# A change to a kernel

A Trainium2 kernel in raw Bass. Each change is traced through the code before it is run; then its result is given, and at the end why.

## The inputs

The reference program's inputs, by name, type and shape:

~~~text
x: float32 [12500, 256]
src: int32 [200000]
dst: int32 [200000]
edge_weight: float32 [200000]
L0_gnn_W: float32 [2, 4, 256, 32]
L0_gnn_b: float32 [2, 4, 32]
L0_gnn_att: float32 [1, 4, 64]
L0_gnn_scale: float32 [2, 4, 32]
L0_gnn_offset: float32 [2, 4, 32]
L1_gnn_W_msg: float32 [512, 256]
L1_gnn_b_msg: float32 [256]
L1_gnn_W_upd: float32 [512, 256]
L1_gnn_b_upd: float32 [256]
L1_gnn_gamma: float32 [256]
L1_gnn_beta: float32 [256]
~~~

## The kernel

This version passes the check below. Parts that the changes do not touch are left out, as marked.

~~~python
import concourse.bass as bass
from concourse import mybir
from contextlib import ExitStack
f32 = mybir.dt.float32
i32 = mybir.dt.int32
bf16 = mybir.dt.bfloat16
ALU = mybir.AluOpType
ACT = mybir.ActivationFunctionType
AX = mybir.AxisListType
N = 12500
E = 200000
NT = 98
# ... lines 13 to 17 left out
NS = 1664
NG = NS // 4
NC = 13
NB = 100
LANES = 125
# ... lines 23 to 28 left out
C_ID, C_IO, C_LT, C_PID, C_STEP, C_DUMP = 0, 128, 256, 384, 385, 398
# ... lines 30 to 51 left out
TABS = [(kind, c0, min(c0 + 4, NC)) for kind in range(2) for c0 in range(0, NC, 4)]
SHARED = {"b_" + n: ("d_" + n, NP) for n in ("hs", "me", "mm", "rc", "rv", "s2", "sc", "sq", "var", "x", "xc", "z")}
SHARED.update({"d_xt" + g: ("a_xt" + g, 16 * (13 if g == "0" else 12)) for g in "0123"})
SHARED.update({"g_" + n: ("d_" + m, NP) for n, m in (("re", "re"), ("at", "lk"), ("tr", "u"))})
SHARED.update({"g_" + n: ("a_" + m, NP) for n, m in (("gm", "gm"), ("ag", "re"), ("xb", "lk"))})
SHARED.update({"g_" + n: ("d_" + m, 2 * NP) for n, m in (("mm", "mm"), ("sq", "sq"), ("add", "x"), ("r1", "rc"), ("v1", "var"))})
# ... lines 58 to 64 stand in the diff
    if isinstance(v, int):
        if v > 0:
            e.wait_ge(sem, v)
    else:
# ... lines 69 to 89 left out
def uses(i, g, d, u):
    return i + ((g - d) // u + 1)
# ... lines 92 to 97 left out
def gnn(nc, x, xT, src, dst, srcB, dstB, ewB, dst0, W0, b0, att, scale, offset, Wm, bm, Wu, bu, gam, bet, cst, out):
    ctx = ExitStack()
    with ctx:
        def sb(name, shape, dt=f32):
            return ctx.enter_context(nc.sbuf_tensor(name, shape, dt))
        sems = {}
        def S(name):
            name = SHARED[name][0] if name in SHARED else name
            if name not in sems:
                sems[name] = ctx.enter_context(nc.semaphore("q_" + name))
            return sems[name]
        def base(name):
            return SHARED[name][1] if name in SHARED else 0
        def waitn(e, name, v):
            if not isinstance(v, int) or v > 0:
                e.wait_ge(S(name), v + base(name))
        def dram(name, shape, dt=f32):
            return nc.dram_tensor(name, shape, dt).ap()
        srcT = dram("d_src", (CROWS, 128), i32)
        dstT = dram("d_dst", (CROWS, 128), i32)
        d_tile = dram("d_tile", (NC, 128), i32)
# ... lines 119 to 124 left out
        d_xp = dram("d_xp", (NROW, 256))
        d_x1 = dram("d_x1", (NROW, 256))
        d_p = dram("d_p", (NROW, 256))
        d_q = dram("d_q", (NROW, 256))
# ... lines 129 to 135 stand in the diff
        trowE = sb("trowE", [1, NS], i32)
        zer = sb("zer", [128, 256])
        flg = sb("flg", [128, 1], i32)
        ident = c[:, C_ID:C_ID + 128]
        iota = c[:, C_IO:C_IO + 128]
        ltri = c[:, C_LT:C_LT + 128]
        ones = sb("ones", [128, 128])
        onesb = sb("onesb", [3, 128], bf16)
        b3 = sb("b3", [3, 3, 256], bf16)
        w0 = sb("w0", [128, 2, 256])
        attb = sb("attb", [128, 256])
# ... lines 147 to 154 stand in the diff
            at = [start]
            def take(*shape):
                n = 1
                for s in shape:
                    n *= s
                v = buf[:, at[0]:at[0] + n]
                at[0] += n
                assert at[0] <= buf.shape[1], at[0]
                if len(shape) == 1:
                    return v
                names = "abcd"[:len(shape)]
                return v.rearrange(f"p ({' '.join(names)}) -> p {' '.join(names)}",
                                   **{k: s for k, s in zip(names, shape)})
            return take
        PS = [ctx.enter_context(nc.psum_tensor(f"ps{i}", [128, 512], f32)) for i in range(8)]
        s_const, s_w, s_pad, s_tab, s_dl = (S(n) for n in ("const", "w", "pad", "tab", "dl"))
        s_A = S("A")
        s_Ap, s_At, s_tl = (S(n) for n in ("Ap", "At", "tl"))
        s_gate = {q.engine: S(f"gate{n}") for n, q in enumerate((nc.gpsimd, nc.vector, nc.scalar, nc.sync))}
        def go(e):
# ... lines 175 to 180 stand in the diff
            return v.rearrange("p (a b) -> p a b", b=n)
        take = carve(big[:, :, :].rearrange("p a b -> p (a b)"))
        dst_i = take(1600).bitcast(i32)
        nxt_i = take(1600).bitcast(i32)
        row_i = take(1600).bitcast(i32)
# ... lines 186 to 196 left out
        take = carve(flat, 8000 + 3456 + 2 * NC * 128)
# ... lines 198 to 203 left out
        take = carve(flat)
# ... lines 205 to 211 left out
        EV = [take(5 * CAP + 1) for _ in range(2)]
        TK = [take(2 * CAP) for _ in range(2)]
        REC = [take(2 * CAP) for _ in range(4)]
# ... lines 215 to 218 left out
        take = carve(A)
        padi = take(128).bitcast(i32)
        cnt = take(100)
        before = take(100)
        diag = take(100)
        thr, first, rows, part, lower, flag, wide = (take(1) for _ in range(7))
        ri = take(1).bitcast(i32)
        st, fi, la, ne, bA, bB, dC = (take(100) for _ in range(7))
        st_i, fi_i, la_i, le_i = (take(100).bitcast(i32) for _ in range(4))
        tS, cS, tfl = (take(NC) for _ in range(3))
        cI, tI = (take(NC).bitcast(i32) for _ in range(2))
        dbi = take(100).bitcast(i32)
        dbase = take(100)
        run, lim, tl, cm, ncnt, nrow, ovA, ov = (take(1) for _ in range(8))
        offi = [take(1).bitcast(i32) for _ in range(4)]
        nci = take(1).bitcast(i32)
        nri = take(1).bitcast(i32)
        dg, nsr, fsl = (take(100) for _ in range(3))
        tSe, cSe, tfe = (take(NC) for _ in range(3))
        cIe, tIe = (take(NC).bitcast(i32) for _ in range(2))
        top = 128 + 100 * 19 + 8 + 8 + 6 + NC * 10
        take = carve(A, top)
# ... lines 241 to 243 left out
        srB = take(1600).bitcast(i32)
        dsB = take(1600).bitcast(i32)
        wB = take(1600)
        take = carve(A, top)
        gR = take(NC, 256)
        wi = take(NS).bitcast(i32)
        sli = take(NS).bitcast(i32)
        gE = take(NC * NT).rearrange("p (a b) -> p a b", a=NC)
        hE = take(NC * NT).rearrange("p (a b) -> p a b", a=NC)
        take = carve(A)
        OH = [take(4, 128) for _ in range(2)]
# ... lines 255 to 266 stand in the diff
        XT1 = [take(4, 128) for _ in range(2)]
        PQ = [take(2, 512) for _ in range(2)]
        YB = take(2, 128)
# ... lines 270 to 274 left out
        take = carve(A)
        OH1 = [take(4, 128) for _ in range(4)]
# ... lines 277 to 280 left out
        take = carve(tabE[:, :, :, :].rearrange("p a b c -> p (a b c)"))
        X2 = [take(2, 256) for _ in range(4)]
        take = carve(A)
# ... lines 284 to 291 left out
        GM, BB = attb[:, :], scb[:, :]
        take = carve(big[:, :, :].rearrange("p a b -> p (a b)"))
        uS = take(1600).bitcast(i32)
        uD = take(1600).bitcast(i32)
        uW = take(1600)
        ukf, uct, ufl, udk, uwc = (take(1) for _ in range(5))
        uki, uk2, uix = (take(1).bitcast(i32) for _ in range(3))
# ... lines 299 to 304 left out
        v6 = take(4).bitcast(i32)
        def pair(t, j):
            return t[bass.ds(j * 256, 256), :].rearrange("(b p) c -> p b c", p=128)
        def sm(g, a, n):
            return small[:, g % 4, a:a + n]
        def bc2(ap):
            return ap.unsqueeze(1).to_broadcast([128, 2, ap.shape[1]])
        hb = [128, 2, 4, 32]
        b4 = [128, 4, 128]
        def h4(ap):
# ... lines 315 to 322 stand in the diff
        def stored_b(e):
            for h, n in ((0, 25), (1, 24)):
                e.wait_ge(S(f"b_s1{h}"), 16 * n)
# ... lines 326 to 332 left out
        def _(e):
# ... lines 334 to 346 left out
            for t, q in ((srcT, zer[:, 0:128].bitcast(i32)), (dstT, padi)):
                e.dma_start(t[1562:1563, 64:128], q[0:1, 0:64]).then_inc(s_tab, 16)
                e.dma_start(t[1563:1664, :], q[0:101, :]).then_inc(s_tab, 16)
            e.dma_start(rows_l[0:14 * 128, :].rearrange("(b p) c -> p b c", p=128),
                        zer[:, :].unsqueeze(1).to_broadcast([128, 14, 256])).then_inc(S("s_lz"), 16)
# ... lines 352 to 364 left out
            e.dma_start(scb[:, :], scale.rearrange("(a o) h d -> a (o h d)", a=1).to_broadcast([128, 256])).then_inc(s_w, 16)
# ... lines 366 to 394 left out
            def load2(j, g, i):
                if not done(j + 2, NP):
                    loadt("d", XT0B, j + 2, g + 2)
                if not done(j, NP):
                    waitn(e, f"d_st{g}", 16 * uses(i, g, 4, 4))
# ... lines 400 to 404 left out
                if not done(j, NP, 3):
                    waitn(e, "d_x", j - 2)
# ... lines 407 to 410 left out
            e.wait_ge(S("e_d"), NG)
# ... lines 412 to 429 left out
            def loadq(j, g, i):
# ... lines 431 to 433 left out
                for k, t in enumerate(ts):
                    e.dma_start(Q1[g % 2][:, k, :], d_q[bass.ds(t * 128, 128), :]).then_inc(S(f"f_q{g}"), 16)
# ... lines 436 to 458 left out
        def _(e):
# ... lines 460 to 463 left out
            e.indirect_dma_start(out=row_i[0:NT + 1, :], out_offset=None, in_=dst.rearrange("(p c) -> p c", p=125),
                                 in_offset=bass.IndirectOffsetOnAxis(ap=ri[0:NT + 1, :], axis=0)).then_inc(S("Ar"), 16)
            e.wait_ge(s_tab, 16 * 8)
            e.wait_ge(s_A, A_CHUNK)
            for k, (t, d) in enumerate(((dstT, gD.bitcast(i32)), (srcT, gS.bitcast(i32)))):
                for cc in range(NC):
                    e.indirect_dma_start(out=d[:, cc, :], out_offset=None, in_=t,
                                         in_offset=bass.IndirectOffsetOnAxis(ap=cI[:, cc:cc + 1], axis=0)).then_inc(S(f"Ag{k}"), 16)
# ... lines 472 to 474 left out
            def sort(j, g, i, a):
                h = g % 2
                if not done(j, NB):
# ... lines 478 to 480 left out
                    e.tensor_tensor(EQ[h][0:LANES], t[:, 0:COLS - 1].unsqueeze(1).to_broadcast(b15),
                                    t.unsqueeze(2).to_broadcast(b15), ALU.subtract).then_inc(S("s_e0"), 1)
                    waitn(e, "s_e0", j + 1)
                    e.tensor_tensor(EQ[h][0:LANES], EQ[h][0:LANES], msk[0:LANES], ALU.add).then_inc(S("s_e1"), 1)
                if not done(j, NB, 3):
                    q = 1 - h
                    ev, tk, rec = EV[q][0:NT], TK[q][0:NT], REC[(g - 3) % 4][0:NT]
                    waitn(e, "s_ev", j - 2)
                    e.tensor_tensor(tk, ev[:, 0:2 * CAP], ev[:, 2 * CAP:4 * CAP], ALU.add).then_inc(S("s_k0"), 1)
                    e.tensor_scalar(offi[(g - 3) % 4][0:NT, :], run[0:NT, :], lim[0:NT, :], None, ALU.min).then_inc(S("s_k1"), 1)
                    e.tensor_scalar(cm[0:NT, :], cm[0:NT, :], ev[:, 5 * CAP:5 * CAP + 1], None, ALU.max).then_inc(S("s_k1"), 1)
                    waitn(e, "s_k1", (j - 3) * 3 + 1)
                    e.tensor_tensor(run[0:NT, :], run[0:NT, :], ev[:, 5 * CAP:5 * CAP + 1], ALU.add).then_inc(S("s_k1"), 1)
                    waitn(e, "s_k0", j - 2)
                    both = rec.rearrange("p (r k) -> p r k", k=2)
                    e.tensor_tensor(both[:, :, 1], tk[:, CAP:2 * CAP], ev[:, 4 * CAP:5 * CAP], ALU.add).then_inc(S("s_k2"), 1)
                    e.tensor_tensor(both[:, :, 0], tk[:, 0:CAP], dbase[0:NT, bass.ds(j - 3, 1)].to_broadcast([NT, CAP]), ALU.add)\
# ... lines 498 to 501 left out
                    e.indirect_dma_start(out=runs_l, out_offset=bass.IndirectOffsetOnAxis(ap=offi[(g - 3) % 4][0:NT, :], axis=1),
                                         in_=rec, in_offset=None).then_inc(S("s_sc"), 16)
                if a:
                    waitn(e, "a_re", j + 1)
                    waitn(e, "a_lk", j + 1)
                    e.tensor_tensor(h4(TS[g % 4][:, :, 128:256]), h4(TS[g % 4][:, :, 0:128]),
                                    bh(sm(g, 16, 8)).unsqueeze(3).to_broadcast(hb), ALU.mult).then_inc(S("a_gm"), 1)
# ... lines 509 to 513 left out
            for cc in range(NC):
                e.indirect_dma_start(out=gR[:, cc, :], out_offset=None, in_=rows_l,
                                     in_offset=bass.IndirectOffsetOnAxis(ap=cIe[:, cc:cc + 1], axis=0)).then_inc(S("tg"), 16)
            e.wait_ge(S("tb"), T_DONE)
# ... lines 518 to 527 stand in the diff
                    q = (g - 1) % 4
                    waitn(e, f"b_in{q}", 16 * uses(i, g, 1, 4))
                    e.tensor_tensor(X1[q], X1[q], bc2(ofb[:, :]), ALU.add).then_inc(S("b_xo"), 1)
                    waitn(e, "b_v", j)
                    e.tensor_copy(big[:, bass.ds(2 * j - 2, 2), :], zer[:, :].unsqueeze(1).to_broadcast([128, 2, 256])).then_inc(S("f_z"), 1)
            drive(e, NP + 1, 4, dense1, tail=2)
# ... lines 534 to 543 stand in the diff
            def sums(j, g, i):
                if not done(j, NP):
                    waitn(e, "g_tr", j - 1)
                    e.tensor_copy(AG[g % 2], big[:, bass.ds(2 * j, 2), :]).then_inc(S("g_ag"), 1)
                if not done(j, NP, 1):
                    q = (g - 1) % 4
                    waitn(e, f"g_in{q}", 16 * uses(i, g, 1, 4))
                    waitn(e, "g_add", j - 4)
                    e.tensor_tensor(XB[q], X2[q], bc2(BB), ALU.add).then_inc(S("g_xb"), 1)
# ... lines 553 to 555 left out
            def slow():
# ... lines 557 to 561 left out
                e.dma_start(scb[:, :], scale.rearrange("(a o) h d -> a (o h d)", a=1).to_broadcast([128, 256])).then_inc(S("u_l"), 16)
                def clear(j, g, i):
                    for a in (acc0, acc1):
                        e.dma_start(a[bass.ds(j * 128, 128), :], zer[:, :]).then_inc(S("u_z"), 16)
                looped(e, NT + 1, clear)
                e.wait_ge(S("u_z"), 32 * (NT + 1))
                def edges(name, tables, acc):
                    def one(j, g, i):
                        waitn(e, name + "v", j * U_EDGE[name] + U_KEYS[name])
                        go(e)
                        for t, k, o in tables:
                            e.indirect_dma_start(out=o[0:LANES, :], out_offset=None, in_=t,
                                                 in_offset=bass.IndirectOffsetOnAxis(ap=k[0:LANES, :], axis=0)).then_inc(S(name + "g"), 16)
                        waitn(e, name + "v", j * U_EDGE[name] + U_EDGE[name])
                        go(e)
                        e.indirect_dma_start(out=acc, out_offset=bass.IndirectOffsetOnAxis(ap=uix[0:LANES, :], axis=0),
                                             in_=uO[0:LANES, :], in_offset=None, compute_op=ALU.add).then_inc(S(name + "s"), 16)
# ... lines 579 to 581 left out
                def middle(j, g, i):
# ... lines 583 to 585 left out
                    e.dma_start(vA, acc0[bass.ds(j * 128, 128), :]).then_inc(S("u_m"), 16)
                    e.dma_start(vX, d_xp[bass.ds(j * 128, 128), :]).then_inc(S("u_m"), 16)
                    waitn(e, "umv", j * U_MID + U_X1)
                    go(e)
                    e.dma_start(d_x1[bass.ds(j * 128, 128), :], vN).then_inc(S("u_s"), 16)
                    waitn(e, "umv", j * U_MID + U_MID)
                    go(e)
                    e.dma_start(d_p[bass.ds(j * 128, 128), :], vPQ[:, 0:256]).then_inc(S("u_s"), 16)
                    e.dma_start(d_q[bass.ds(j * 128, 128), :], vPQ[:, 256:512]).then_inc(S("u_s"), 16)
# ... lines 595 to 599 left out
                def final(j, g, i):
# ... lines 601 to 603 left out
                    e.dma_start(vA, acc1[bass.ds(j * 128, 128), :]).then_inc(S("u_m"), 16)
                    e.dma_start(vX, d_x1[bass.ds(j * 128, 128), :]).then_inc(S("u_m"), 16)
# ... lines 606 to 609 left out
                    else:
                        e.dma_start(out[bass.ds(j * 128, 128), :], vN).then_inc(S("u_o"), 16)
                looped(e, NT, final, tail=1)
                e.wait_ge(S("u_o"), 16 * NT)
            unsorted(e, "pool_u", slow)
        @block.scalar
        def _(e):
# ... lines 617 to 624 stand in the diff
                    waitn(e, "s_e1", j + 1)
                    e.activation(EQ[h][0:LANES], EQ[h][0:LANES], ACT.Square).then_inc(S("s_e2"), 1)
                    waitn(e, "s_e2", j + 1)
                    e.activation(EQ[h][0:LANES], EQ[h][0:LANES], ACT.Relu, scale=-1.0, bias=1.0).then_inc(S("s_eq"), 1)
                    waitn(e, "s_L", j + 1)
                    waitn(e, "s_pr", j - 1)
                    e.activation(LB[h][0:LANES, :], PS[h][0:LANES, 0:NT], ACT.Copy).then_inc(S("s_lb"), 1)
                if a:
                    waitn(e, f"a_ts{g}", 16 * uses(i, g, 4, 4))
                    waitn(e, "a_mm", j + 1)
                    e.activation(TS[g % 4][:, :, 0:128], q2(PS[6 + h][:, 0:256]), ACT.Relu).then_inc(S("a_re"), 1)
                if not done(j, NB, 2):
# ... lines 637 to 639 left out
                    e.activation(EV[h][0:NT, :], PS[4 + h][0:NT, 0:5 * CAP + 1], ACT.Copy).then_inc(S("s_ev"), 1)
            sorting(e, sort)
            e.wait_ge(S("s_sc"), 16 * NB)
            for t0 in range(0, NT, 14):
                e.activation(big[:, t0:t0 + 14, :], zer[:, :].unsqueeze(1).to_broadcast([128, 14, 256]), ACT.Copy).then_inc(S("e_z"), 1)
            for n, (kind, c0, c1) in enumerate(TABS):
                e.wait_ge(S("tp"), n + 2)
                v = PS[n % 2][:, 0:(c1 - c0) * 128]
                if kind == 0:
                    e.activation(wi[:, c0 * 128:c1 * 128], v, ACT.Copy).then_inc(S("ta"), 1)
                else:
                    e.activation(tabE[:, c0 * 32:c1 * 32, 1, :], v.rearrange("p (a b) -> p a b", b=4), ACT.Copy).then_inc(S("ta"), 1)
            def own(j, g, i):
                h = g % 2
                def square():
                    waitn(e, "d_rv", j - 2)
# ... lines 656 to 678 stand in the diff
                    for k in range(4):
                        a = e.activation(GB[q][:, k, :], GB[q][:, k, :], ACT.Copy, scale=tabE[:, j - 1, 1, k:k + 1])
                    a.then_inc(S("e_sw"), 1)
            drive(e, NG // 8, 4, merged(own, edge0), tail=4)
            edge0(NG, 0, NG // 4)
            e.wait_ge(S("e_acc"), 4 * NG)
            for g in range(4):
                e.wait_ge(S(f"d_st{g}"), 16 * (13 if g == 0 else 12))
            def densb(j, g, i):
                h = g % 2
                if not done(j, NP, 2):
                    waitn(e, "b_var", j - 1)
                    e.activation(sm(g - 2, 64, 8), sm(g - 2, 56, 8), ACT.Sqrt).then_inc(S("b_sq"), 1)
                if not done(j, NP, 3):
                    waitn(e, "b_v2", j - 2)
                    e.activation(sm(g - 3, 100, 2), sm(g - 3, 98, 2), ACT.Sqrt).then_inc(S("b_sr"), 1)
                if not done(j, NP, 1):
                    waitn(e, "b_rv", j - 2)
                    waitn(e, "b_xc", j)
                    e.activation(SQ1[1 - h], XC1[1 - h], ACT.Square).then_inc(S("b_s2"), 1)
                if not done(j, NP, 4):
                    waitn(e, "b_tr", j - 3)
                    e.activation(XT1[h], q4(PS[h][:, :]), ACT.Copy).then_inc(S("b_xt"), 1)
                if not done(j, NP, 5):
                    waitn(e, f"b_s3{1 - h}", 32 * uses2(i, g, 7))
                    waitn(e, "b_mm", j - 4)
                    for b in range(2):
                        e.activation(PQ[1 - h][:, b, :], PS[2 + 2 * (1 - h) + b][:, :], ACT.Copy).then_inc(S("b_pq"), 1)
                if not done(j, NP, 3):
                    waitn(e, f"b_s1{1 - h}", 16 * uses2(i, g, 5))
                    waitn(e, "b_tr", j - 4)
                    waitn(e, "b_rn", j - 2)
                    for b in range(2):
                        e.activation(XN[1 - h][:, b, :], X1[(g - 3) % 4][:, b, :], ACT.Identity,
# ... lines 713 to 728 stand in the diff
                    e.activation(OT1[g % 2], q4(PS[g % 2][:, :]), ACT.Copy).then_inc(S("f_ot"), 1)
                if not done(j, NG, 1):
                    waitn(e, "f_m", 2 * j)
                    e.activation(M1[(g - 1) % 2], M1[(g - 1) % 2], ACT.Relu).then_inc(S("f_re"), 1)
            drive(e, NG + 1, 4, edge1, tail=5)
            waitn(e, "f_acc", 4 * NG)
            def densg(j, g, i):
                h = g % 2
                if not done(j, NP, 3):
                    waitn(e, "g_v1", j - 2)
                    e.activation(sm(g - 3, 100, 2), sm(g - 3, 98, 2), ACT.Sqrt).then_inc(S("g_sq"), 1)
                if not done(j, NP, 1):
                    waitn(e, "g_mm", j - 2)
                    waitn(e, "g_tr", j)
                    e.activation(XT2[1 - h], q4(PS[5 - h][:, :]), ACT.Copy)
                    e.activation(AT[1 - h], q4(PS[1 - h][:, :]), ACT.Copy).then_inc(S("g_at"), 1)
                if not done(j, NP, 4):
                    waitn(e, "g_v2", j - 3)
                    e.activation(sm(g - 4, 50, 2), sm(g - 4, 48, 2), ACT.Sqrt).then_inc(S("g_sr"), 1)
                if not done(j, NP, 2):
                    waitn(e, "g_n1", 2 * (j - 3))
                    waitn(e, "g_mm", j - 1)
                    e.activation(H2[h], q2(PS[2 + h][:, :]), ACT.Relu).then_inc(S("g_re"), 1)
                if not done(j, NP, 3):
                    waitn(e, "g_n2", 2 * (j - 4))
                    waitn(e, "g_rn", j - 2)
                    for b in range(2):
                        e.activation(N2[1 - h][:, b, :], H2[1 - h][:, b, :], ACT.Identity,
                                     bias=sm(g - 3, 104 + b, 1), scale=sm(g - 3, 102 + b, 1)).then_inc(S("g_n1"), 1)
                if not done(j, NP, 4):
                    waitn(e, f"g_st{h}", 16 * uses2(i, g, 6))
                    waitn(e, "g_rm", j - 3)
                    for b in range(2):
                        e.activation(O2[h][:, b, :], N2[h][:, b, :], ACT.Identity,
                                     bias=sm(g - 4, 54 + b, 1), scale=sm(g - 4, 52 + b, 1)).then_inc(S("g_n2"), 1)
            drive(e, NP + 4, 4, densg, head=2, tail=5)
        @block.tensor
        def _(e):
# ... lines 767 to 773 left out
            for n, (kind, c0, c1) in enumerate(TABS):
                if c0 == 0:
                    e.wait_ge(s_A, (A_LOC, A_LOC + 1)[kind])
                wait(e, s_At, n - 1)
# ... lines 778 to 782 left out
            def bias(o, n):
                return e.matmul(o, onesb[0:3, :], b3[0:3, n, :], start=False, stop=True)
            def half(o, t, b, c0, n):
                for k in range(2):
                    e.matmul(o, t[:, k, b * 128:(b + 1) * 128], w0[:, k, c0:c0 + 128], start=(k == 0), stop=False)
                return e.matmul(o, onesb[0:3, :], b3[0:3, 0, c0:c0 + 128], start=False, stop=True)
            e.wait_ge(S("s_prep"), S_PREP)
            e.wait_ge(s_At, len(TABS))
            def sort(j, g, i, a):
# ... lines 792 to 810 left out
                if a:
                    waitn(e, "a_re", j - 1)
                    waitn(e, f"a_xt{g}", 16 * uses(i, g, 0, 4))
                    for b in range(2):
                        m = half(PS[6 + h][:, b * 128:(b + 1) * 128], XT0[g], b, 128, 0)
# ... lines 816 to 828 left out
            for n, (kind, c0, c1) in enumerate(TABS):
                wait(e, S("ta"), n - 1)
                for cc in range(c0, c1):
                    m = e.transpose(PS[n % 2][:, (cc - c0) * 128:(cc - c0 + 1) * 128],
                                    gR[:, cc, :].rearrange("p (r k) -> p k r", k=2)[:, kind, :], ident)
                m.then_inc(S("tp"), 1)
# ... lines 835 to 844 stand in the diff
                if not done(j, NG, 1):
                    q = (g - 1) % 2
                    waitn(e, "e_acc", 4 * (j - 2))
                    waitn(e, "e_oh", j)
                    waitn(e, "e_sw", j)
                    for k in range(4):
                        m = e.matmul(PS[4 + 2 * q + k // 2][:, (k % 2) * 256:(k % 2) * 256 + 256],
                                     OH[q][:, k, :], GB[(g - 1) % 4][:, k, :], start=True, stop=True)
                    m.then_inc(S("e_d"), 1)
            drive(e, NG // 8, 4, merged(own, edge0), tail=4)
            edge0(NG, 0, NG // 4)
            def densb(j, g, i):
                h = g % 2
                if not done(j, NP, 4):
                    waitn(e, "b_pq", 2 * (j - 5))
                    waitn(e, "b_xt", j - 3)
                    for b in range(2):
# ... lines 862 to 864 left out
                        m = bias(o[:, 0:256], 1)
# ... lines 866 to 877 left out
            def edge1(j, g, i):
                if not done(j, NG):
                    waitn(e, "f_ot", j - 1)
                    waitn(e, "f_oh", j + 1)
# ... lines 882 to 884 left out
                if not done(j, NG, 3):
# ... lines 886 to 891 left out
                    m.then_inc(S("f_ag"), 1)
                if not done(j, NG, 1):
# ... lines 894 to 896 left out
                    waitn(e, f"f_q{(g - 1) % 4}", 64 * uses(i, g, 1, 4))
# ... lines 898 to 903 left out
            def densg(j, g, i):
                h = g % 2
                if not done(j, NP):
                    waitn(e, "g_at", j - 1)
                    waitn(e, "g_ag", j + 1)
                    waitn(e, f"g_in{g}", 16 * uses(i, g, 0, 4))
# ... lines 910 to 931 left out
            def slow():
# ... lines 933 to 943 left out
                def middle(j, g, i):
# ... lines 945 to 951 left out
                    bias(PS[3][:, 0:256], 1).then_inc(S("ump"), 1)
# ... lines 953 to 955 left out
                def final(j, g, i):
# ... lines 957 to 965 left out
                    bias(PS[5][:, 0:256], 2).then_inc(S("ufp"), 1)
# ... lines 967 to 969 left out
        def _(e):
# ... lines 971 to 1086 left out
            def sort(j, g, i, a):
                h = g % 2
                if not done(j, NB):
                    waitn(e, "s_O", j - 3)
                    b49 = [LANES, COLS, NT // 2, 2]
                    e.tensor_tensor(twos(ohs(OHS[g][L])), iotaB[L, 0:NT].rearrange("p (n t) -> p n t", t=2).unsqueeze(1).to_broadcast(b49),
                                    tfp[L, bass.ds(j * COLS, COLS), :].unsqueeze(2).to_broadcast(b49), ALU.is_equal).then_inc(S("s_oh"), 1)
                if not done(j, NB, 1):
                    waitn(e, "s_F", j - 2)
                    waitn(e, "s_lb", j)
                    e.tensor_tensor(PR[1 - h][L], ohs(OHS[(g - 1) % 4][L]),
                                    LB[1 - h][L, :].unsqueeze(1).to_broadcast([LANES, COLS, NT]), ALU.mult).then_inc(S("s_pr"), 1)
                if a:
# ... lines 1100 to 1102 left out
                    e.tensor_tensor(UN, f, bc2(attb[:, 128:256]), ALU.mult).then_inc(S("a_u"), 1)
# ... lines 1104 to 1116 left out
                if a:
                    waitn(e, "a_u", j + 1)
                    e.tensor_reduce(bh(sm(g, 0, 8)), h4(UN), AX.X, ALU.add).then_inc(S("a_ar"), 1)
# ... lines 1120 to 1157 left out
            T1(e.tensor_tensor(gE[:, :, 0:NT - 1], a[:, 0:NT - 1].unsqueeze(1).to_broadcast(b13),
                               c[:, C_STEP:C_STEP + NC].unsqueeze(2).to_broadcast(b13), ALU.is_le))
            T1(e.tensor_tensor(hE[:, :, 0:NT - 1], gE[:, :, 0:NT - 1], dC[:, 0:NT - 1].unsqueeze(1).to_broadcast(b13), ALU.mult))
            T1(e.tensor_reduce(tSe, gE[:, :, 0:NT - 1], AX.X, ALU.add))
            T1(e.tensor_copy(tIe, tSe))
            assert m[0] == T_TILE
            T1(e.tensor_reduce(cSe, hE[:, :, 0:NT - 1], AX.X, ALU.add))
# ... lines 1165 to 1171 left out
            T1(e.tensor_scalar(tabD[:, :, :], wi.rearrange("p (a b) -> p a b", b=4), float(NROW - 1), None, ALU.min))
            assert m[0] == T_DONE
            def own(j, g, i):
# ... lines 1175 to 1219 stand in the diff
                p0, p1, p2 = (not done(j, NP, k) for k in range(3))
                return [[deviation] * p2, [scaled] * p2, [added] * p2, [attention] * p0, [attention_sum] * p0 + [squares] * p1,
# ... lines 1222 to 1227 stand in the diff
                if p2:
                    e.load(regs, trowE[0:1, bass.ds(j * 4 - 8, 4)])
# ... lines 1230 to 1236 stand in the diff
                        waitn(e, "e_acc", (j - 2) * 4 + k)
                        e.tensor_tensor(big[:, ts[k], :], big[:, ts[k], :],
                                        PS[4 + 2 * (g % 2) + k // 2][:, (k % 2) * 256:(k % 2) * 256 + 256], ALU.add)\
                         .then_inc(S("e_acc"), 1)
            drive(e, NG // 8, 4, merged(own, edge0), tail=4)
            for j in (NG, NG + 1):
                edge0(j, j % 4, j // 4)
            e.wait_ge(S("e_acc"), 4 * NG)
            for g in range(4):
                e.wait_ge(S(f"d_st{g}"), 16 * (13 if g == 0 else 12))
            def densb(j, g, i):
                h = g % 2
                p0, p1, p2, p3 = (not done(j, NP, k) for k in (0, 1, 2, 3))
                if p3:
                    waitn(e, "b_sr", j - 2)
                    e.reciprocal(sm(g - 3, 102, 2), sm(g - 3, 100, 2)).then_inc(S("b_r2"), 1)
                if p0:
                    waitn(e, "b_v", j)
                    e.tensor_tensor(h4(YB), h4(big[:, bass.ds(2 * j, 2), 0:128]), ats[:, bass.ds(2 * j, 2), :].unsqueeze(3).to_broadcast(hb), ALU.mult)\
# ... lines 1256 to 1260 left out
                if p1:
                    waitn(e, "b_s2", j)
                    e.tensor_reduce(bh(sm(g - 1, 48, 8)), h4(SQ1[1 - h]), AX.X, ALU.add).then_inc(S("b_rv"), 1)
# ... lines 1264 to 1266 left out
                if p2:
                    waitn(e, "b_sq", j - 1)
                    e.reciprocal(sm(g - 2, 72, 8), sm(g - 2, 64, 8)).then_inc(S("b_rc"), 1)
                if p0:
                    waitn(e, "b_xc", j)
                    waitn(e, "b_y", j + 1)
                    e.tensor_tensor(VV, YB, big[:, bass.ds(2 * j, 2), 128:256], ALU.add).then_inc(S("b_v"), 1)
                if p2:
                    waitn(e, "b_rc", j - 1)
                    e.tensor_tensor(h4(Z1), h4(XC1[h]), bh(sm(g - 2, 72, 8)).unsqueeze(3).to_broadcast(hb), ALU.mult)\
                     .then_inc(S("b_z"), 1)
                if p0:
                    waitn(e, "b_v", j + 1)
                    e.tensor_reduce(bh(sm(g, 32, 8)), h4(VV), AX.X, ALU.add).then_inc(S("b_hs"), 1)
                if p2:
                    waitn(e, "b_z", j - 1)
                    e.tensor_tensor(Z2, Z1, bc2(scb[:, 128:256]), ALU.mult).then_inc(S("b_sc"), 1)
# ... lines 1284 to 1291 left out
                if p0:
                    waitn(e, "b_me", j + 1)
                    e.tensor_tensor(h4(XC1[h]), h4(VV), bh(sm(g, 40, 8)).unsqueeze(3).to_broadcast(hb), ALU.subtract)\
# ... lines 1295 to 1303 left out
                    waitn(e, "b_ag", 2 * (j - 1))
                    e.tensor_scalar(sm(g - 2, 98, 2), sm(g - 2, 92, 4).rearrange("p (b t) -> p b t", t=2)[:, :, 1], 1e-5, None, ALU.add)\
                     .then_inc(S("b_v2"), 1)
# ... lines 1307 to 1318 stand in the diff
                    e.load(regs, trow[0:1, bass.ds(j * 4 - 16, 4)])
                    ts = [e.snap(r, min_val=0, max_val=NT - 1) for r in regs]
                    waitn(e, "f_ag", j - 3)
# ... lines 1322 to 1327 left out
                def message(h):
                    if p1:
                        p = (g - 1) % 2
                        if h == 0:
                            waitn(e, "f_ag", j - 2)
                            waitn(e, "f_qe", j)
                            waitn(e, f"f_g{(g - 1) % 4}", 64 * uses(i, g, 1, 4))
                        e.tensor_tensor(M1[p][:, 2 * h:2 * h + 2, :], G1[(g - 1) % 4][:, 2 * h:2 * h + 2, :],
# ... lines 1336 to 1343 stand in the diff
            waitn(e, "f_acc", 4 * NG)
            e.wait_ge(s_w, 16 * 16)
            def densg(j, g, i):
                h = g % 2
# ... lines 1348 to 1362 left out
                def factors(p, lag, mv, sq, rc, rn, names):
                    if p:
                        waitn(e, names[0], j - lag + 1)
                        e.reciprocal(sm(g - lag, rc, 2), sm(g - lag, sq, 2)).then_inc(S(names[1]), 1)
# ... lines 1367 to 1374 left out
                if p3:
                    waitn(e, "g_n1", 2 * (j - 2))
                    n2 = N2[1 - h]
                    e.tensor_tensor(n2, n2, bc2(GM), ALU.mult).then_inc(S("g_gm"), 1)
# ... lines 1379 to 1539 left out
~~~

## The check

Each version is built for the chip and then run in the instruction-level simulator with its race detector on. The run must end, and the outputs must be finite and agree with the reference within bounds. A version can fail by a data race, a semaphore race, a deadlock, NaN or inf, wrong values, a read of memory that it has not written, or a refusal by the build. The simulator fills memory that was never written with NaN and refuses most reads of bytes that still belong to an earlier tile.

## Change 1, to the kernel above

~~~diff
--- before.py
+++ after.py
@@ -58,7 +58,7 @@
 SHARED.update({"g_" + n: ("b_" + n, NP) for n in ("rn", "sr", "r2", "v2")})
 SHARED.update({"g_" + n: ("b_" + m, 2 * NP) for n, m in (("n1", "nm"), ("b1", "bn"), ("a1", "ag"))})
 SHARED.update({"f_" + n: ("s_" + m, NB) for n, m in (("oh", "oh"), ("m", "pr"), ("acc", "rk"), ("tr", "L"), ("ag", "F"), ("qe", "O"),
-                                                     ("ot", "lb"), ("re", "ev"), ("win", "e2"), ("ix", "eq"))})
+                                                     ("ot", "lb"), ("re", "ev"), ("sq", "e2"))})
 SHARED.update({"b_y": ("s_or", NB), "b_v": ("s_pay", NB), "b_xo": ("s_e0", NB)})
 SHARED.update({"ump": ("u0p", 2 * 1600), "u1p": ("e_d", NG), "ufp": ("tp", 1 + len(TABS)), "umv": ("tb", T_DONE), "u_w": ("u_l", 96)})
 def wait(e, sem, v):
@@ -129,7 +129,8 @@
         big = sb("big", [128, NT, 256])
         tabE = sb("tabE", [128, NG, 2, 4])
         tabD = sb("tabD", [128, NG, 4], i32)
-        tabF = sb("tabF", [128, NG, 2, 4])
+        tabN = sb("tabN", [128, NG, 4])
+        tabS = sb("tabS", [128, NG, 4], i32)
         c = sb("cstb", [128, CW])
         ats = sb("ats", [128, NT, 4])
         trow = sb("trow", [1, NS], i32)
@@ -147,8 +148,6 @@
         scb = sb("scb", [128, 256])
         ofb = sb("ofb", [128, 256])
         A = sb("arena", [128, AW])
-        win = sb("win", [128, 4, 2, 4])
-        idx = sb("idx", [128, 4, 4], i32)
         small = sb("small", [128, 4, 112])
         wm = sb("wm", [128, 2, 512])
         def carve(buf, start=0):
@@ -175,6 +174,8 @@
             gate(e, s_gate[e.engine])
         def q4(ap):
             return ap.rearrange("p (a b) -> p a b", a=4)
+        def q2(ap):
+            return ap.rearrange("p (a b) -> p a b", a=2)
         def b16(v):
             return v.bitcast(bf16)
         def grid(v, n):
@@ -255,12 +256,13 @@
         GB = [take(4, 256) for _ in range(4)]
         XT0B = [take(2, 256) for _ in range(4)]
         X0 = [take(2, 256) for _ in range(4)]
-        FS = [take(2, 128) for _ in range(2)]
         US = take(2, 128)
-        XC0 = [take(2, 128) for _ in range(2)]
         SQ0 = [take(2, 128) for _ in range(2)]
-        Z0 = take(2, 128)
-        Y0 = take(2, 128)
+        FS = [q2(PS[2 + h][:, 0:256]) for h in range(2)]
+        XC0 = [q2(PS[1][:, 256 * h:256 * h + 256]) for h in range(2)]
+        iotaP = PS[0][:, 0:128]
+        def so(g, a, n):
+            return PS[0][:, 128 + 80 * (g % 4) + a:128 + 80 * (g % 4) + a + n]
         take = carve(A)
         X1 = [take(2, 256) for _ in range(4)]
         XN = [take(2, 256) for _ in range(2)]
@@ -315,8 +317,6 @@
             return ap.rearrange("p b (h d) -> p b h d", h=4)
         def bh(ap):
             return ap.rearrange("p (b h) -> p b h", b=2)
-        def q2(ap):
-            return ap.rearrange("p (a b) -> p a b", a=2)
         def done(j, last, lag=0):
             return isinstance(j, int) and not 0 <= j - lag < last
         block = ctx.enter_context(nc.Block())
@@ -518,10 +518,9 @@
             e.wait_ge(s_tl, 64)
             def gath0(j, g, i):
                 waitn(e, "e_d", j - 3)
-                waitn(e, "e_ix", j + 1)
                 for k in range(4):
                     e.indirect_dma_start(out=GB[g][:, k, :], out_offset=None, in_=d_t,
-                                         in_offset=bass.IndirectOffsetOnAxis(ap=idx[:, g, k:k + 1], axis=0)).then_inc(S(f"e_g{g}"), 16)
+                                         in_offset=bass.IndirectOffsetOnAxis(ap=tabD[:, j, k:k + 1], axis=0)).then_inc(S(f"e_g{g}"), 16)
             drive(e, NG, 4, gath0)
             def dense1(j, g, i):
                 if not done(j, NP, 1):
@@ -534,10 +533,9 @@
             stored_b(e)
             def gath(j, g, i):
                 waitn(e, "f_m", 2 * (j - 3))
-                waitn(e, "f_ix", j + 1)
                 for k in range(4):
                     e.indirect_dma_start(out=G1[g][:, k, :], out_offset=None, in_=d_p,
-                                         in_offset=bass.IndirectOffsetOnAxis(ap=idx[:, g, k:k + 1], axis=0)).then_inc(S(f"f_g{g}"), 16)
+                                         in_offset=bass.IndirectOffsetOnAxis(ap=tabS[:, j, k:k + 1], axis=0)).then_inc(S(f"f_g{g}"), 16)
             drive(e, NG, 4, gath)
             waitn(e, "f_acc", 4 * NG)
             e.wait_ge(s_w, 16 * 16)
@@ -617,8 +615,11 @@
             e.wait_ge(s_pad, 3)
             for n, (kind, c0, c1) in enumerate(TABS):
                 e.wait_ge(s_Ap, n + 3)
-                e.activation(tabF[:, c0 * 32:c1 * 32, kind, :],
-                             PS[n % 2][:, 0:(c1 - c0) * 128].rearrange("p (a b) -> p a b", b=4), ACT.Copy).then_inc(s_At, 1)
+                v = PS[n % 2][:, 0:(c1 - c0) * 128].rearrange("p (a b) -> p a b", b=4)
+                if kind == 0:
+                    e.activation(tabN[:, c0 * 32:c1 * 32, :], v, ACT.Copy, scale=-1.0).then_inc(s_At, 1)
+                else:
+                    e.activation(tabS[:, c0 * 32:c1 * 32, :], v, ACT.Copy).then_inc(s_At, 1)
             def sort(j, g, i, a):
                 h = g % 2
                 if not done(j, NB):
@@ -656,23 +657,16 @@
                     waitn(e, "d_xc", j)
                     e.activation(SQ0[1 - h], XC0[1 - h], ACT.Square).then_inc(S("d_s2"), 1)
                 def relu():
-                    waitn(e, "d_xc", j - 1)
                     waitn(e, "d_mm", j + 1)
-                    e.activation(FS[h], q2(PS[3][:, 0:256]), ACT.Relu).then_inc(S("d_re"), 1)
+                    e.activation(FS[h], FS[h], ACT.Relu).then_inc(S("d_re"), 1)
                 def root():
                     waitn(e, "d_var", j)
-                    e.activation(sm(g - 1, 64, 8), sm(g - 1, 56, 8), ACT.Sqrt).then_inc(S("d_sq"), 1)
+                    e.activation(so(g - 1, 64, 8), so(g - 1, 56, 8), ACT.Sqrt).then_inc(S("d_sq"), 1)
                 p0, p1 = not done(j, NP), not done(j, NP, 1)
                 return [[], [square] * p1, [relu] * p0, [], [], [], [], [root] * p1]
             e.wait_ge(S("tb"), T_DONE)
-            def index0(j, g):
-                e.activation(idx[:, g % 4, :], tabD[:, j, :], ACT.Copy).then_inc(S("e_ix"), 1)
-            index0(0, 0)
-            index0(1, 1)
+            e.activation(iotaP, iota, ACT.Copy).then_inc(S("e_io"), 1)
             def edge0(j, g, i):
-                if not done(j + 2, NG):
-                    waitn(e, f"e_g{(g + 2) % 4}", 64 * uses(i, g, 2, 4))
-                    index0(j + 2, g + 2)
                 if not done(j, NG, 1):
                     q = (g - 1) % 4
                     waitn(e, f"e_g{q}", 64 * uses(i, g, 1, 4))
@@ -713,16 +707,17 @@
                                      bias=sm(g - 3, 104 + b, 1), scale=sm(g - 3, 102 + b, 1)).then_inc(S("b_nm"), 1)
             drive(e, NP + 5, 4, densb, head=2, tail=6)
             stored_b(e)
-            def window1(j, g):
-                e.activation(win[:, g % 4, :, :], tabF[:, j, :, :], ACT.Copy).then_inc(S("f_win"), 1)
-                e.activation(idx[:, g % 4, :], tabF[:, j, 1, :], ACT.Copy).then_inc(S("f_ix"), 1)
-            window1(0, 0)
-            window1(1, 1)
+            def onehot(j, g):
+                waitn(e, "f_ag", j - 3)
+                for k in range(4):
+                    s = e.activation(OH1[g % 4][:, k, :], iota, ACT.Square, bias=tabN[:, j, k:k + 1])
+                s.then_inc(S("f_sq"), 1)
+                waitn(e, "f_sq", j + 1)
+                e.activation(OH1[g % 4], OH1[g % 4], ACT.Relu, scale=-1.0, bias=1.0).then_inc(S("f_oh"), 1)
+            onehot(0, 0)
             def edge1(j, g, i):
-                if not done(j + 2, NG):
-                    waitn(e, f"f_g{(g + 2) % 4}", 64 * uses(i, g, 2, 4))
-                    waitn(e, "f_oh", j - 1)
-                    window1(j + 2, g + 2)
+                if not done(j + 1, NG):
+                    onehot(j + 1, g + 1)
                 if not done(j, NG):
                     waitn(e, "f_qe", j - 1)
                     waitn(e, "f_tr", j + 1)
@@ -835,10 +830,12 @@
             e.wait_ge(S("tb"), T_DONE)
             def own(j, g, i):
                 def product():
-                    waitn(e, "d_re", j)
+                    waitn(e, "d_u", j - 1)
+                    waitn(e, "d_hs", j - 1)
+                    waitn(e, "d_xc", j - 1)
                     waitn(e, f"d_xt{g}", 16 * uses(i, g, 0, 4))
                     for b in range(2):
-                        m = half(PS[3][:, b * 128:(b + 1) * 128], XT0B[g], b, 0, 0)
+                        m = half(PS[2 + g % 2][:, b * 128:(b + 1) * 128], XT0B[g], b, 0, 0)
                     m.then_inc(S("d_mm"), 1)
                 return [[product] * (not done(j, NP))] + [[]] * 7
             def edge0(j, g, i):
@@ -1175,45 +1172,44 @@
                 h = g % 2
                 def deviation():
                     waitn(e, "d_sq", j - 1)
-                    e.reciprocal(sm(g - 2, 72, 8), sm(g - 2, 64, 8)).then_inc(S("d_rc"), 1)
-                    waitn(e, "d_sc", j - 2)
+                    e.reciprocal(sm(g - 2, 72, 8), so(g - 2, 64, 8)).then_inc(S("d_rc"), 1)
+                    waitn(e, "d_s2", j - 1)
                     waitn(e, "d_rc", j - 1)
-                    e.tensor_tensor(h4(Z0), h4(XC0[h]), bh(sm(g - 2, 72, 8)).unsqueeze(3).to_broadcast(hb), ALU.mult)\
+                    e.tensor_tensor(h4(XC0[h]), h4(XC0[h]), bh(sm(g - 2, 72, 8)).unsqueeze(3).to_broadcast(hb), ALU.mult)\
                      .then_inc(S("d_z"), 1)
                 def scaled():
-                    waitn(e, "d_x", j - 2)
                     waitn(e, "d_z", j - 1)
-                    e.tensor_tensor(Y0, Z0, bc2(scb[:, 0:128]), ALU.mult).then_inc(S("d_sc"), 1)
+                    e.tensor_tensor(XC0[h], XC0[h], bc2(scb[:, 0:128]), ALU.mult).then_inc(S("d_sc"), 1)
                 def added():
                     q = (g - 2) % 4
                     waitn(e, f"d_in{q}", 16 * uses(i, g, 2, 4) + (16 if known(j, lambda j: j - 2 == NP - 1) else 0))
                     waitn(e, "d_sc", j - 1)
                     x0 = X0[q][:, :, 0:128]
-                    e.tensor_tensor(x0, x0, Y0, ALU.add).then_inc(S("d_x"), 1)
+                    e.tensor_tensor(x0, x0, XC0[h], ALU.add).then_inc(S("d_x"), 1)
                 def attention():
                     waitn(e, "d_ar", j)
                     waitn(e, "d_re", j + 1)
                     e.tensor_tensor(US, FS[h], bc2(attb[:, 0:128]), ALU.mult).then_inc(S("d_u"), 1)
                 def attention_sum():
                     waitn(e, "d_u", j + 1)
-                    e.tensor_reduce(bh(sm(g, 0, 8)), h4(US), AX.X, ALU.add).then_inc(S("d_ar"), 1)
+                    e.tensor_reduce(bh(so(g, 0, 8)), h4(US), AX.X, ALU.add).then_inc(S("d_ar"), 1)
                 def squares():
                     waitn(e, "d_s2", j)
-                    e.tensor_reduce(bh(sm(g - 1, 48, 8)), h4(SQ0[1 - h]), AX.X, ALU.add).then_inc(S("d_rv"), 1)
+                    e.tensor_reduce(bh(so(g - 1, 48, 8)), h4(SQ0[1 - h]), AX.X, ALU.add).then_inc(S("d_rv"), 1)
                 def head_sums():
-                    e.tensor_reduce(bh(sm(g, 32, 8)), h4(FS[h]), AX.X, ALU.add).then_inc(S("d_hs"), 1)
+                    e.tensor_reduce(bh(so(g, 32, 8)), h4(FS[h]), AX.X, ALU.add).then_inc(S("d_hs"), 1)
                     waitn(e, "d_ar", j + 1)
-                    e.scalar_tensor_tensor(sm(g, 16, 8), sm(g, 0, 8), 0.2, sm(g, 0, 8), ALU.mult, ALU.max).then_inc(S("d_lk"), 1)
+                    e.tensor_scalar(sm(g, 16, 8), so(g, 0, 8), 0.2, None, ALU.mult).then_inc(S("d_lk"), 1)
                 def variance():
                     waitn(e, "d_rv", j)
-                    e.tensor_scalar(sm(g - 1, 56, 8), sm(g - 1, 48, 8), 1.0 / 32, 1e-9, ALU.mult, ALU.add).then_inc(S("d_var"), 1)
+                    e.tensor_scalar(so(g - 1, 56, 8), so(g - 1, 48, 8), 1.0 / 32, 1e-9, ALU.mult, ALU.add).then_inc(S("d_var"), 1)
                 def means():
                     waitn(e, "d_hs", j + 1)
-                    e.tensor_scalar(sm(g, 40, 8), sm(g, 32, 8), 1.0 / 32, None, ALU.mult).then_inc(S("d_me"), 1)
+                    e.tensor_scalar(sm(g, 40, 8), so(g, 32, 8), 1.0 / 32, None, ALU.mult).then_inc(S("d_me"), 1)
                     waitn(e, "d_lk", j + 1)
-                    e.tensor_copy(ats[:, bass.ds(2 * j, 2), :], bh(sm(g, 16, 8))).then_inc(S("d_as"), 1)
+                    e.tensor_tensor(ats[:, bass.ds(2 * j, 2), :], bh(sm(g, 16, 8)), bh(so(g, 0, 8)), ALU.max).then_inc(S("d_as"), 1)
                 def centred():
-                    waitn(e, "d_z", j - 1)
+                    waitn(e, "d_x", j - 1)
                     waitn(e, "d_me", j + 1)
                     e.tensor_tensor(h4(XC0[h]), h4(FS[h]), bh(sm(g, 40, 8)).unsqueeze(3).to_broadcast(hb), ALU.subtract)\
                      .then_inc(S("d_xc"), 1)
@@ -1222,6 +1218,7 @@
                         [head_sums] * p0 + [variance] * p1, [means] * p0, [centred] * p0]
             e.wait_ge(s_tl, 64)
             e.wait_ge(S("e_z"), 7)
+            e.wait_ge(S("e_io"), 1)
             regs = [e.alloc_register(f"dvt{k}") for k in range(4)]
             def edge0(j, g, i):
                 p2 = not done(j, NG, 2)
@@ -1230,7 +1227,7 @@
                     ts = [e.snap(r, min_val=0, max_val=NT - 1) for r in regs]
                 waitn(e, "e_d", j - 1)
                 if not done(j, NG):
-                    e.tensor_tensor(OH[g % 2], iota.unsqueeze(1).to_broadcast(b4),
+                    e.tensor_tensor(OH[g % 2], iotaP.unsqueeze(1).to_broadcast(b4),
                                     tabE[:, j, 0, :].unsqueeze(2).to_broadcast(b4), ALU.is_equal).then_inc(S("e_oh"), 1)
                 if p2:
                     for k in range(4):
@@ -1307,12 +1304,6 @@
             drive(e, NP + 3, 4, densb, tail=4)
             e.wait_ge(S("f_z"), NP)
             stored_b(e)
-            def onehot(j, g):
-                waitn(e, "f_ag", j - 3)
-                waitn(e, "f_win", j + 1)
-                e.tensor_tensor(OH1[g % 4], iota.unsqueeze(1).to_broadcast(b4),
-                                win[:, g % 4, 0, :].unsqueeze(2).to_broadcast(b4), ALU.is_equal).then_inc(S("f_oh"), 1)
-            onehot(0, 0)
             def edge1(j, g, i):
                 p1, p4 = not done(j, NG, 1), not done(j, NG, 4)
                 if p4:
@@ -1336,8 +1327,6 @@
                                         q2(PS[2 + h][:, :]), ALU.add).then_inc(S("f_m"), 1)
                 for k in range(4):
                     add(k)
-                if not done(j + 1, NG):
-                    onehot(j + 1, g + 1)
                 message(0)
                 message(1)
             drive(e, NG + 4, 4, edge1, head=2, tail=8)
~~~

### Trace

1. The hunks, in order.
   - SHARED: `f_win` and `f_ix` go. `f_sq` is placed on `s_e2`.
   - `tabF` [128,416,2,4] becomes `tabN` (f32) and `tabS` (i32), each [128,416,4].
   - `win` and `idx` go.
   - `q2` moves up.
   - `FS` moves to PS[2] and PS[3]. `XC0` becomes two halves of PS[1]. `iotaP` takes PS[0] columns 0:128, and `so` takes PS[0] columns 128:448. `Z0` and `Y0` go.
   - Both gather loops index `tabD` and `tabS` directly.
   - Scalar fills `tabN` negated and `tabS` as i32.
   - `relu` works in place, `root` uses `so`, `e_io` replaces `e_ix`, and `onehot` moves from Vector to Scalar as Square plus Relu.
   - `product` writes PS[2 + g % 2].
   - Vector's `own` works in PSUM, the edge0 one-hot reads `iotaP`, and Vector's old `onehot` goes.

2. Space. `tabF` was 416·8·4 = 13312 bytes per partition. `tabN` and `tabS` are 6656 each, so the sum is unchanged, and `win` and `idx` free more. `so` ends at 128 + 80·3 + 72 = 440 of 512 columns. XC0[1] ends at column 512. All of it fits.

3. Is any Vector instruction given two tensors from PSUM? The Trainium skill's PSUM page says the second would read as zeros.
   - `deviation` has XC0 with `sm`, `scaled` has XC0 with `scb`, and `added` has `x0` with XC0.
   - `attention` has FS with `attb`, and `centred` has FS with `sm`.
   - The new max has `bh(sm(g, 16, 8)), bh(so(g, 0, 8))`, and OH has `iotaP` with `tabE`.
   - Each has one PSUM input, and every PSUM write is fp32. The old `scalar_tensor_tensor` was split for this reason. No GpSimd or DMA line printed names FS, XC0 or `so`.

4. Reuse of FS. `product` for tile 2 waits `d_u`, `d_hs` and `d_xc` at j - 1 = 1, so tile 0's three Vector readers are finished before PS[2] is rewritten. Tile 48 waits for 47, which covers tile 46. `relu` waits `d_mm` j + 1. `half` for b=1 opens with start=True and clears the bank's bits, but the b=0 columns already have all their matmuls.

5. Reuse of XC0 as bytes. `centred(j)` writes half h after `waitn(e, "d_x", j - 1)`, which covers tile j-2, the last user. `deviation` waits `d_s2` j - 1, so tile j-2's Square has read the half before it is scaled in place. By address this closes.

6. First reads. `iotaP` is written by `e.activation(iotaP, iota, ACT.Copy).then_inc(S("e_io"), 1)`, and Vector waits for `e_io` 1 before edge0. PS[0] was last used by the TABS transposes, and both sides have passed `tb` T_DONE. Each `so` field is written before it is read: 0 by `d_ar`, 32 by `d_hs`, 48 by `d_rv`, 56 by `d_var`, 64 by `d_sq`.

7. Bank sharing. Which engines use PS[0] during own and edge0?
   - Scalar's `root` is `e.activation(so(g - 1, 64, 8), so(g - 1, 56, 8), ACT.Sqrt)`: it reads and writes PS[0].
   - Vector reads `iotaP.unsqueeze(1)` in PS[0] for every OH, and also runs reductions and small operations on `so`.
   - `root(j)` waits only `d_var` ≥ j, raised in Vector's slot 5. Vector then goes on to that slot's edge0 and to slots 6 and 7. OH in those trips waits `e_d` (from `waitn(e, "e_d", j - 1)`) and never `d_sq`. The first wait on `d_sq` is in `deviation` of the next trip.
   - With trip j=1, `variance` of tile 0 raises `d_var` to 1. Scalar may run Sqrt of tile 0 in its slot 7 while Vector runs OH for edge groups near 13 to 15. The e_d/e_sw chain keeps the engines near each other but does not put Sqrt before or after one particular OH.

8. Does different columns save it? The Trainium skill's PSUM page says any two of TensorE, ScalarE and VectorE in one bank and quadrant at once collide, read against read included and with disjoint columns. It says a PSUM guard must be by bank × quadrant. All 128 partitions are used on both sides, so the quadrants coincide. Nothing printed separates Sqrt from OH.

9. PS[1] likewise. Scalar's `square` reads `XC0[1 - h]` after `d_xc` j and `d_rv` j - 2. Vector's `deviation` and `scaled` in slots 0 and 1 of the same trip read and write `XC0[h]`. `deviation` waits `d_s2` j - 1, which is the Square before this one. At j=2, Square of tile 1 (half 1) and the scaling of tile 0 (half 0) are both released by earlier events, with no edge between them. This is a second unordered pair in one bank, and here Vector also writes.

10. PS[2] and PS[3]: could `relu` on FS[h] meet a Vector reader of the same bank? The product waits of step 4 put tile j-2's readers first, and `attention` waits `d_re` j + 1. The other bank holds the other tile. This one closes.

11. Gathers. GpSimd passes `tb` T_DONE before gath0, so `tabD` is complete. `tabS` is filled before the tables are counted on `s_At`, long before `gath`. G1 and GB reuse still waits `f_m` and `e_d`. The index operand now carries the loop variable, `tabS[:, j, k:k + 1]`. The Trainium skill does not say whether that is accepted, so it stays an open risk.

12. One-hot on Scalar. For integer d, Relu(1 - d²) is 1 at d = 0 and 0 elsewhere, so values agree. The Relu waits `f_sq` j + 1 on base NB, and `s_e2` had exactly NB increments. `f_oh` now adds Scalar increments to a semaphore Vector raised in sorting. Scalar has passed `s_sc` 16·NB, so that use is over.

13. Deadlock in edge1? Scalar trip j waits `f_ag` j - 2, which is tile j-3, done in Tensor's trip j. That trip needs `f_oh` j + 1 (Scalar trip j-1), `f_ot` j - 1 (trip j-2) and earlier messages. No cycle shows in the printed lines. OH1 overlays X1, and Scalar passes `stored_b` before the first `onehot`.

14. Weighing. Byte-level ordering, operand legality and counts hold. What does not hold is ordering by bank: Sqrt against OH in PS[0], and Square against the XC0 scaling in PS[1], are Scalar and Vector accesses with no edge between them. The PS[1] pair first meets at trip 2, the PS[0] pair at trip 1. Actual overlap depends on timing, but the missing order is there on every schedule. The forecast is a PSUM bank conflict. The remaining doubts are whether the detector counts disjoint columns of one bank, and the gather offset that carries the loop variable.

Verdict before the run: it fails with a data race (chance of passing: 37 in 100).

### Result

The version failed with a data race.

~~~text
PsumBankConflict: PSUM bank conflict (core 0): Activation READ(ps0) and the earlier DVE READ(ps0) both use PSUM bank 0, partitions 0-31, and nothing orders them: the earlier instruction is DVE instruction #1264 and engine Activation is only synchronized with DVE instructions through #1256.
Prior Instruction I-62533 : DVE TensorTensor wait:S[q_e_d]>=14 out=[dt.float32@arena_set+512:[[11830, 128], [1, 512]]] in=[dt.float32@ps0_set:[[512, 128], [0, 4], [1, 128]], dt.float32@tabE_set+120:[[3328, 128], [1, 4], [0, 128]]] op=AluOpType.is_equal  update:S[q_e_oh]++1
Current Instruction I-31961 : ACT Activation wait:S[q_d_var]>=1 out=[dt.float32@ps0_set+192:[[512, 128], [1, 8]]] in=[dt.float32@ps0_set+184:[[512, 128], [1, 8]], 0, 1, 0] func=ActivationFunctionType.Sqrt  update:S[q_d_sq]++1
~~~

## Why change 1 failed

Another version passed the same check. Against the failing version (the hunks that bear on the fault; one other is left out):

~~~diff
--- before.py
+++ after.py
@@ -258,8 +258,10 @@
         X0 = [take(2, 256) for _ in range(4)]
         US = take(2, 128)
         SQ0 = [take(2, 128) for _ in range(2)]
-        FS = [q2(PS[2 + h][:, 0:256]) for h in range(2)]
-        XC0 = [q2(PS[1][:, 256 * h:256 * h + 256]) for h in range(2)]
+        def FS(j):
+            return q2(PS[1 + j % 3][:, 0:256])
+        def SD(j):
+            return PS[1 + j % 3][:, 256:264]
         iotaP = PS[0][:, 0:128]
         def so(g, a, n):
             return PS[0][:, 128 + 80 * (g % 4) + a:128 + 80 * (g % 4) + a + n]
@@ -655,13 +657,13 @@
                 def square():
                     waitn(e, "d_rv", j - 2)
                     waitn(e, "d_xc", j)
-                    e.activation(SQ0[1 - h], XC0[1 - h], ACT.Square).then_inc(S("d_s2"), 1)
+                    e.activation(SQ0[1 - h], FS(j - 1), ACT.Square).then_inc(S("d_s2"), 1)
                 def relu():
                     waitn(e, "d_mm", j + 1)
-                    e.activation(FS[h], FS[h], ACT.Relu).then_inc(S("d_re"), 1)
+                    e.activation(FS(j), FS(j), ACT.Relu).then_inc(S("d_re"), 1)
                 def root():
                     waitn(e, "d_var", j)
-                    e.activation(so(g - 1, 64, 8), so(g - 1, 56, 8), ACT.Sqrt).then_inc(S("d_sq"), 1)
+                    e.activation(SD(j - 1), sm(g - 1, 56, 8), ACT.Sqrt).then_inc(S("d_sq"), 1)
                 p0, p1 = not done(j, NP), not done(j, NP, 1)
                 return [[], [square] * p1, [relu] * p0, [], [], [], [], [root] * p1]
             e.wait_ge(S("tb"), T_DONE)
@@ -1172,24 +1172,23 @@
                 h = g % 2
                 def deviation():
                     waitn(e, "d_sq", j - 1)
-                    e.reciprocal(sm(g - 2, 72, 8), so(g - 2, 64, 8)).then_inc(S("d_rc"), 1)
-                    waitn(e, "d_s2", j - 1)
+                    e.reciprocal(sm(g - 2, 72, 8), SD(j - 2)).then_inc(S("d_rc"), 1)
                     waitn(e, "d_rc", j - 1)
-                    e.tensor_tensor(h4(XC0[h]), h4(XC0[h]), bh(sm(g - 2, 72, 8)).unsqueeze(3).to_broadcast(hb), ALU.mult)\
+                    e.tensor_tensor(h4(FS(j - 2)), h4(FS(j - 2)), bh(sm(g - 2, 72, 8)).unsqueeze(3).to_broadcast(hb), ALU.mult)\
                      .then_inc(S("d_z"), 1)
                 def scaled():
                     waitn(e, "d_z", j - 1)
-                    e.tensor_tensor(XC0[h], XC0[h], bc2(scb[:, 0:128]), ALU.mult).then_inc(S("d_sc"), 1)
+                    e.tensor_tensor(FS(j - 2), FS(j - 2), bc2(scb[:, 0:128]), ALU.mult).then_inc(S("d_sc"), 1)
                 def added():
                     q = (g - 2) % 4
                     waitn(e, f"d_in{q}", 16 * uses(i, g, 2, 4) + (16 if known(j, lambda j: j - 2 == NP - 1) else 0))
                     waitn(e, "d_sc", j - 1)
                     x0 = X0[q][:, :, 0:128]
-                    e.tensor_tensor(x0, x0, XC0[h], ALU.add).then_inc(S("d_x"), 1)
+                    e.tensor_tensor(x0, x0, FS(j - 2), ALU.add).then_inc(S("d_x"), 1)
                 def attention():
                     waitn(e, "d_ar", j)
                     waitn(e, "d_re", j + 1)
-                    e.tensor_tensor(US, FS[h], bc2(attb[:, 0:128]), ALU.mult).then_inc(S("d_u"), 1)
+                    e.tensor_tensor(US, FS(j), bc2(attb[:, 0:128]), ALU.mult).then_inc(S("d_u"), 1)
                 def attention_sum():
                     waitn(e, "d_u", j + 1)
                     e.tensor_reduce(bh(so(g, 0, 8)), h4(US), AX.X, ALU.add).then_inc(S("d_ar"), 1)
@@ -1197,21 +1196,21 @@
                     waitn(e, "d_s2", j)
                     e.tensor_reduce(bh(so(g - 1, 48, 8)), h4(SQ0[1 - h]), AX.X, ALU.add).then_inc(S("d_rv"), 1)
                 def head_sums():
-                    e.tensor_reduce(bh(so(g, 32, 8)), h4(FS[h]), AX.X, ALU.add).then_inc(S("d_hs"), 1)
+                    e.tensor_reduce(bh(so(g, 32, 8)), h4(FS(j)), AX.X, ALU.add).then_inc(S("d_hs"), 1)
                     waitn(e, "d_ar", j + 1)
                     e.tensor_scalar(sm(g, 16, 8), so(g, 0, 8), 0.2, None, ALU.mult).then_inc(S("d_lk"), 1)
                 def variance():
                     waitn(e, "d_rv", j)
-                    e.tensor_scalar(so(g - 1, 56, 8), so(g - 1, 48, 8), 1.0 / 32, 1e-9, ALU.mult, ALU.add).then_inc(S("d_var"), 1)
+                    e.tensor_scalar(sm(g - 1, 56, 8), so(g - 1, 48, 8), 1.0 / 32, 1e-9, ALU.mult, ALU.add).then_inc(S("d_var"), 1)
                 def means():
                     waitn(e, "d_hs", j + 1)
                     e.tensor_scalar(sm(g, 40, 8), so(g, 32, 8), 1.0 / 32, None, ALU.mult).then_inc(S("d_me"), 1)
                     waitn(e, "d_lk", j + 1)
                     e.tensor_tensor(ats[:, bass.ds(2 * j, 2), :], bh(sm(g, 16, 8)), bh(so(g, 0, 8)), ALU.max).then_inc(S("d_as"), 1)
                 def centred():
-                    waitn(e, "d_x", j - 1)
+                    waitn(e, "d_hs", j + 1)
                     waitn(e, "d_me", j + 1)
-                    e.tensor_tensor(h4(XC0[h]), h4(FS[h]), bh(sm(g, 40, 8)).unsqueeze(3).to_broadcast(hb), ALU.subtract)\
+                    e.tensor_tensor(h4(FS(j)), h4(FS(j)), bh(sm(g, 40, 8)).unsqueeze(3).to_broadcast(hb), ALU.subtract)\
                      .then_inc(S("d_xc"), 1)
                 p0, p1, p2 = (not done(j, NP, k) for k in range(3))
                 return [[deviation] * p2, [scaled] * p2, [added] * p2, [attention] * p0, [attention_sum] * p0 + [squares] * p1,
~~~

The change put Vector's one-hot operand `iotaP` (PS[0] columns 0:128) and Scalar's `root` operands `so` into one bank. The printed Sqrt reads ps0+184 and writes ps0+192, that is `so(0, 56, 8)` and `so(0, 64, 8)`: tile 0, trip j=1, released by `d_var` ≥ 1. The printed Vector read waits `e_d` ≥ 14 and takes `tabE` at 120 = 15·8, so it is the one-hot of group 15. Scalar's latest tie to Vector there is the `d_var` increment of `variance`, likely #1256. Vector goes on to #1264 without waiting for `d_sq`, which it first awaits in `deviation` at j=2. Columns 0:128 and 184:200 are disjoint, but the rule, stated by the message and by the PSUM page, is per bank and quadrant, read against read included.

Before the change `iota`, `sm` and `XC0` were in SBUF, so these operands put Scalar and Vector in no common bank.

The repair cures it. `variance` now writes `sm(g - 1, 56, 8)`, `root` reads that and writes `SD(j - 1)` in PS[1 + (j - 1) % 3], and `deviation` reads `SD(j - 2)`. In these loops the printed code leaves PS[0] to Vector.

A chip would be harmed when the two overlap: the PSUM page measured ScalarE-read with VectorE-read as colliding, mostly with wrong data. That overlap is not run here.

The trace in hindsight. Steps 7 and 8 decided it: Sqrt of tile 0 at trip 1 against a one-hot "near 13 to 15". The message shows group 15, columns disjoint. One clause of step 7 does not fit the count: if `variance` is #1256, the eight instructions up to #1264 are group 14's one-hot and four adds, the two of `means` and group 15's one-hot, so slot 5's edge0 ran before `variance` and not after it. The order inside `merged` is not printed, and the step's conclusion stands. Step 9's second pair, Square against the scaling in PS[1], also holds in the failing code; no run reached it. The passing version lacks it: `FS(j - 1)` and `FS(j - 2)` are in different banks. Both doubts of step 14 are settled: the detector does count disjoint columns, and the gather offset `tabD[:, j, k:k + 1]`, which the repair leaves alone, stands in a version that passed. Step 13 rested partly on printed lines only.

To carry over. When a change moves SBUF operands into PSUM, list for each bank every engine that touches it and look for a semaphore between each pair of engines, even when both only read and their columns are disjoint.
